# A change to a kernel

A Trainium2 kernel in raw Bass. Each change is traced through the code before it is run; then its result is given, and at the end why.

## The inputs

From the reference program:

~~~python
kernel_name = 'mk_xattn_ffn_d4_seqx_r8_3784f4'
~~~

The reference program's inputs, by name, type and shape:

~~~text
x: float32 [8, 256, 128]
ctx_1024: float32 [8, 512, 128]
fside_BxS2_0: float32 [8, 512]
mask_Bx1xSxS2_ik0: int32 [8, 1, 256, 512]
mask_BxS2_bf1: bool [8, 512]
L0_ffn_router_w: float32 [16, 128]
L0_ffn_router_b: float32 [16]
L0_ffn_w1: float32 [512, 128]
L0_ffn_b1: float32 [512]
L0_ffn_w2: float32 [128, 512]
L0_ffn_b2: float32 [128]
L1_xattn_Wv: float32 [128, 128]
L1_xattn_Wk: float32 [128, 128]
L1_xattn_Wq: float32 [128, 128]
L1_xattn_Wo: float32 [128, 128]
L1_xattn_bo: float32 [128]
L1_ffn_norm1_w: float32 [128]
L1_ffn_w1: float32 [512, 128]
L1_ffn_act_scale: float32 [1]
L1_ffn_act_bias: float32 [1]
L1_ffn_norm2_w: float32 [512]
L1_ffn_w2: float32 [128, 512]
L2_xattn_Wq: float32 [1024, 128]
L2_xattn_Wkv: float32 [2048, 128]
L2_xattn_Wout: float32 [128, 1024]
L2_xattn_b_out: float32 [128]
L2_ffn_wqkv: float32 [2, 128, 1536]
L2_ffn_q_scale: float32 [2, 64]
L2_ffn_k_scale: float32 [2, 64]
L2_ffn_wo: float32 [2, 512, 128]
L2_ffn_ln_g: float32 [2, 128]
L2_ffn_ln_b: float32 [2, 128]
L2_ffn_w1: float32 [2, 128, 682]
L2_ffn_b1: float32 [2, 682]
L2_ffn_w2: float32 [2, 341, 128]
L2_ffn_b2: float32 [2, 128]
L3_xattn_wq: float32 [128, 128]
L3_xattn_bq: float32 [128]
L3_xattn_wk: float32 [128, 128]
L3_xattn_bk: float32 [128]
L3_xattn_wv: float32 [128, 128]
L3_xattn_bv: float32 [128]
L3_xattn_wo: float32 [128, 128]
L3_xattn_bo: float32 [128]
L3_ffn_clip_x: float32 [1]
L3_ffn_clip_down: float32 [1]
L3_ffn_w_gate: float32 [352, 128]
L3_ffn_w_up: float32 [352, 128]
L3_ffn_w_down: float32 [128, 352]
~~~

## The kernel

This version passes the check below. Parts that the changes do not touch are left out, as marked.

~~~python
import numpy as np
import concourse.bass as bass
from concourse import mybir
from contextlib import ExitStack
F32 = mybir.dt.float32
BF16 = mybir.dt.bfloat16
I32 = mybir.dt.int32
U8 = mybir.dt.uint8
ACT = mybir.ActivationFunctionType
ALU = mybir.AluOpType
AX = mybir.AxisListType
P = 128
B = 8
D = 128
S = 256
KV = 512
TPB = S // P
CPB = KV // P
# ... lines 19 to 22 left out
BLK = 32
# ... lines 24 to 27 left out
        self.sem = ctx.enter_context(nc.semaphore(name))
        self.before = 0
    def after(self, n):
        return self.sem, n + self.before
# ... lines 32 to 60 left out
class Machine:
    def __init__(self, nc, ctx, dram):
# ... lines 63 to 120 left out
        self.s_drained = [sig("s_drained_even"), sig("s_drained_odd")]
# ... lines 122 to 172 left out
def sbuf(m, ctx, name, shape, dt=F32):
    return ctx.enter_context(m.nc.sbuf_tensor(name, shape, dt))
def psum(m, ctx, name, shape, dt=F32):
# ... lines 176 to 218 left out
class Norm:
# ... lines 220 to 228 left out
    def vector(self, dve, b, u, src):
        self.moments(dve, b, src)
        self.scale(dve, b, u, src)
# ... lines 232 to 242 left out
    def scale(self, dve, b, u, src):
# ... lines 244 to 259 left out
def l0_cross_attention(m):
    nc, d, x, k = m.nc, m.dram, m.x, m.consts
    with ExitStack() as ctx:
        sb = lambda name, shape, dt=F32: sbuf(m, ctx, f"{name}_l0x", shape, dt)
        norm = Norm(m, ctx, NT, "l0x", buffers=1)
        ctxT = sb("ctxT", [P, (B + 1) * KV])
        rows = sb("rows", [P, (B + 1) * CPB, D])
# ... lines 267 to 274 left out
        s_ps = [psum(m, ctx, f"s_ps{j}_l0x", [P, KV]) for j in range(TPB)]
        t_ps = [psum(m, ctx, f"t_ps{j}_l0x", [P, KV]) for j in range(TPB)]
        y_ps = [psum(m, ctx, f"y_ps{u}_l0x", [P, TPB * D]) for u in range(2)]
        with nc.Block() as block:
            @block.sync
            def _(sp):
                for b in range(B + 1):
# ... lines 282 to 284 left out
                    sp.dma_start(rows[:, b * CPB:(b + 1) * CPB, :], d["ctx"][b * KV:(b + 1) * KV, :].rearrange("(c p) d -> p c d", p=P))\
# ... lines 286 to 293 left out
            def _(dve):
                norm.vector(dve, 0, 0, lambda j: x[:, j, :])
                def find_max(b, u, j):
                    dve.wait_ge(*m.scores_ready.after(TPB * b + j + 1))
                    dve.tensor_reduce(nmax[:, u, j:j + 1], s_ps[j][:], AX.X, ALU.max, negate=True).then_inc(m.max_ready.sem, 1)
# ... lines 299 to 318 left out
            def _(act):
                turn_all(m, None, act, ring, first, None, xnT)
                def exponential(b, u, j):
                    act.wait_ge(*m.max_ready.after(TPB * b + j + 1))
                    act.activation(probs[j][:], s_ps[j][:], ACT.Exp, bias=nmax[:, u, j:j + 1],
# ... lines 324 to 338 left out
            def _(pe):
                turn_all(m, pe, None, ring, first, norm.xn[0], None)
                def scores(i, u, j):
# ... lines 342 to 344 left out
                    pe.matmul(s_ps[j][:], xs[u][:, j * P:(j + 1) * P], ctxT[:, bass.ds(b * KV, KV)], start=True, stop=True)\
# ... lines 346 to 349 left out
                with pe.Fori(0, PAIRS) as i:
                    for u in range(2):
# ... lines 352 to 361 left out
                        for j in range(TPB):
                            pe.wait_ge(*m.turned_copied.after(TPB * b + j + 1))
                            for c in range(CPB):
                                ins = pe.matmul(y_ps[u][:, j * D:(j + 1) * D], pT[j][:, c, :], rows[:, bass.ds(CPB * b + c, 1), :],
# ... lines 366 to 389 left out
def l0_block_ffn(m):
# ... lines 391 to 395 left out
    NB, TOP, HC = 16, 4, 4
    LOW, CHOSEN = -3.0e38, 3.0e38
    T, BT = B * S, 512
    STEPS, TS = T // BT, BT // P
    with ExitStack() as ctx:
        sb = lambda name, shape, dt=F32: sbuf(m, ctx, f"{name}_l0f", shape, dt)
# ... lines 402 to 558 left out
class FirstKeys:
    STACK = [(0, 0, 0), (8, 0, 1), (16, 1, 0), (24, 1, 1), (32, 0, 2), (40, 2, 0)]
    def __init__(self, m, tag, biased):
        self.held = ExitStack()
        sb = lambda name, shape, dt=F32: sbuf(m, self.held, f"{name}_{tag}_first", shape, dt)
# ... lines 564 to 568 left out
        self.kT = [sb(f"kT{b}", [P, HEADS // 2, KV], BF16) for b in range(2)]
# ... lines 570 to 592 left out
    def move(self, sp):
# ... lines 594 to 597 left out
        for b in range(2):
            if b == 0:
                sp.wait_ge(*self.ones_set)
                for kT in self.kT:
                    for r in (self.ones_row, 64 + self.ones_row):
                        sp.dma_start(kT[r:r + 3, :, :], self.ones[:].unsqueeze(1).to_broadcast([3, HEADS // 2, KV]))\
                            .then_inc(m.first_keys_landed[0].sem, 16)
            sp.wait_ge(*self.split[b])
            for w in range(2):
                for row, _, of_k in self.STACK:
                    sp.dma_start(self.kT[b][64 * w + row:64 * w + row + HD, :, :], self.split_of[b][64 * w:64 * w + 64, of_k, 0:KV])\
                        .then_inc(m.first_keys_landed[b].sem, 16)
            if self.key_bias is not None:
                if b == 0:
                    sp.wait_ge(*self.bias_there)
                for w in range(2):
                    sp.dma_start(self.kT[b][64 * w + 48:64 * w + 51, :, :],
# ... lines 615 to 652 left out
def pair_attention(m, tag, wq, wk, wv, wo, bo, bq=None, bk=None, bv=None, mask=None, mask_t=None, key_bias=None, follow=None):
    nc, d, x, k = m.nc, m.dram, m.x, m.consts
    HD, PP = D // HEADS, HEADS // 2
    T = B * PP
    LEAD = 7
    NST, NV = 3, 2
    biased, masked = key_bias is not None, mask is not None
# ... lines 660 to 683 left out
    with ExitStack() as ctx:
        sb = lambda name, shape, dt=F32: sbuf(m, ctx, f"{name}_{tag}", shape, dt)
        st, mv = sb("st", [P, B, TPB, 6]), sb("mv", [P, B, TPB, 2])
        ve, rs = sb("ve", [P, B, TPB]), sb("rs", [P, B, TPB])
        xn = [sb(f"xn{u}", [P, TPB, D]) for u in range(2)]
        xnT = [sb(f"xnT{u}", [P, S]) for u in range(2)]
        wq_s, wv_s, wo_s, bo_s = sb("wq", [P, P]), sb("wv", [P, P]), sb("wo", [P, D]), sb("bo", [1, D])
        ctxT = sb("ctxT", [P, (B - 2) * KV])
        q_all = sb("q_all", [P, S])
        wk_s, k_all, rest, parts, zero = first.wk, first.k_all[:, 0, :], first.rest, first.parts, first.zero
        kT = first.kT + [sb("kT2", [P, PP, KV], BF16)]
# ... lines 695 to 701 stand in the diff
        mT = [sb(f"mT{u}", [24, S], BF16) for u in range(2)]
        if biased:
            halves = [t[:, 4 // n * u:4 // n * (u + 1), :] for t, n in ((m.first_pairs.kT, 1), (m.first_pairs.v, 2)) for u in range(2)]
            pT = [t.rearrange("p a n -> p (a n)").rearrange("p (w c s) -> p w c s", w=2, c=CPB) for t in halves]
            o = [t[:].rearrange("p (g s) -> p g s", g=4) for t in (m.first_pairs.wk, m.first_pairs.wv)]
        else:
            pT = [sb(f"pT{u}", [P, 2, CPB, S]) for u in range(4)]
            o = [sb(f"o{u}", [P, 4, S]) for u in range(2)]
        inv = sb("inv", [P, TPB, HEADS])
        on, onT = sb("on", [P, TPB, D]), sb("onT", [P, S])
        if bq is not None:
            bq_s, bk_s, bv_s, bv_all = sb("bq", [P, 1]), first.bk, sb("bv", [P, 1]), sb("bv_all", [P, P])
        if masked:
            mask_i = [sb(f"mask_i{u}", [P, TPB, KV], I32) for u in range(2)]
            maskT_i = [sb(f"maskT_i{u}", [P, CPB, S], I32) for u in range(2)]
            mask_b = [sb(f"mask_b{u}", [P, TPB, KV], BF16) for u in range(2)]
            maskT_b = [sb(f"maskT_b{u}", [P, CPB, S], BF16) for u in range(2)]
            maskR_b = [sb(f"maskR_b{u}", [P, CPB, S], BF16) for u in range(2)]
        if biased:
            kb_rows = first.kb_rows
        st_ps = [psum(m, ctx, f"st_ps{n}_{tag}", [P, 2, 512]) for n in range(2)]
# ... lines 723 to 728 stand in the diff
        is_drained = lambda job, b, j: m.misc_drained.after(number[job, b, j] + 1)
        CTX_PARTS = [range(2, 3), range(3, 5), range(5, B)]
        ctx_landed = lambda b: [m.ctx_landed[n].after(16) for n, part in enumerate(CTX_PARTS) if b in part][0]
        ctx_of = lambda b: ctxT[:, (b - 2) * KV:(b - 1) * KV] if b >= 2 else first.ctxT[:, b * KV:(b + 1) * KV]
        landed = lambda sems, b, per: sems[b % len(sems)].after(per * (b // len(sems) + 1))
        QUERIES = 16 * 2 * len(STACK)
        ONES = [2 * biased, 2 * biased, 2 + 2 * biased]
        stack_landed = lambda b: m.stack_landed[b % NST].after(STACKED * (b // NST + (b % NST == 2)) + (QUERIES if b % NST < 2 else 0) + 16 * ONES[b % NST])
        split = split_parts
        def split_k(eng, step, at):
            split(eng, step, at, k_all, lambda r: parts[:, r, 0:KV], rest[:, 0:KV], zero[:], m.k_split)
        def split_q(eng, step, at):
            split(eng, step, at, q_all[:], lambda r: parts[:, r, KV:], rest[:, KV:], zero[:, 0:S], m.q_split)
        with nc.Block() as block:
            @block.sync
            def _(sp):
# ... lines 745 to 754 left out
                def turn_mask_t(b):
                    sp.wait_ge(*m.mask_t_ready.after(b + 1))
                    for lo, hi, to in ((BLK, P, 0), (0, BLK, P - BLK)):
                        sp.dma_start(maskR_b[b % 2][to:to + hi - lo, :, :], maskT_b[b % 2][lo:hi, :, :])\
                            .then_inc(m.mask_r_landed[b % 2].sem, 16)
                def stack_k(b, w):
                    if w == 0:
                        sp.wait_ge(*m.k_split.after(b - 1))
                        if b >= NST:
                            sp.wait_ge(*m.st_filled.after(2 * PP * (b - NST + 1)))
                    for row, _, of_k in STACK:
                        sp.dma_start(kT[b % NST][64 * w + row:64 * w + row + HD, :, :], parts[64 * w:64 * w + 64, of_k, 0:KV])\
                            .then_inc(m.stack_landed[b % NST].sem, 16)
                    if biased:
                        sp.dma_start(kT[b % NST][64 * w + 48:64 * w + 51, :, :],
                                     kb_rows[3 * b:3 * b + 3, :].unsqueeze(1).to_broadcast([3, PP, KV]))\
                            .then_inc(m.stack_landed[b % NST].sem, 16)
                def stack_q(b, w):
                    if w == 0:
                        sp.wait_ge(*m.q_split.after(b + 1))
                    for row, of_q, _ in STACK:
                        sp.dma_start(q[b % NST][64 * w + row:64 * w + row + HD, :, :], parts[64 * w:64 * w + 64, of_q, KV:])\
                            .then_inc(m.stack_landed[b % NST].sem, 16)
                def set_ones(n):
                    for w in range(2):
                        if n == 2:
                            sp.dma_start(kT[n][64 * w + R1:64 * w + R2, :, :], first.ones[:].unsqueeze(1).to_broadcast([3, PP, KV]))\
# ... lines 782 to 785 left out
                def move_max(b, half):
                    n = 2 * b + half
                    sp.wait_ge(*is_drained(MX, b, half))
                    for w in range(2):
                        sp.dma_start(q[b % NST][64 * w + R1:64 * w + R2, 4 * half:4 * half + 4, :], mT[n % 2][12 * w:12 * w + 12, :])\
# ... lines 791 to 794 left out
                if masked:
# ... lines 796 to 806 left out
                if masked:
# ... lines 808 to 813 left out
                if masked:
                    load_mask_t(1)
                set_ones(2)
                if masked:
# ... lines 818 to 822 left out
                for b in range(2, B):
                    if masked:
# ... lines 825 to 834 left out
                    if masked:
                        turn_mask_t(b - 1)
                    move_max(b - 1, 0)
                if masked:
# ... lines 839 to 841 left out
                if masked:
# ... lines 843 to 846 left out
            def _(pool):
# ... lines 848 to 852 left out
                def convert_mask(b):
                    pool.wait_ge(*landed(m.mask_landed, b, 16))
                    if b >= 2:
                        for n in range(2):
                            pool.wait_ge(*m.s_drained[n].after(2 * PP * (b - 1)))
                    pool.tensor_scalar(mask_b[b % 2][:], mask_i[b % 2][:], 0.0, MASKED, ALU.is_equal, ALU.mult).then_inc(m.mask_ready.sem, 1)
# ... lines 859 to 877 left out
                def add_bias(b):
# ... lines 879 to 881 left out
                    rows = x[:, TPB * b:TPB * (b + 1), :]
                    pool.tensor_tensor(rows, rows, bo_all[:].unsqueeze(1).to_broadcast([P, TPB, D]), ALU.add).then_inc(m.bias_added.sem, 1)
                def split_max(b, half):
                    n = 2 * b + half
                    for u in range(2):
                        pool.wait_ge(*m.s_drained[u].after(8 * (n + 1)))
# ... lines 888 to 894 left out
                if masked:
# ... lines 896 to 904 left out
                if masked:
                    convert_mask_t(0)
                order = []
                for b in range(B):
# ... lines 909 to 911 left out
                    if masked and b >= 1:
# ... lines 913 to 915 left out
                if follow is not None:
                    order += [(8 * b + 15.6, follow.power, (pool, b)) for b in range(B if biased else B - 1)]
                    if masked:
# ... lines 919 to 922 left out
            def _(dve):
# ... lines 924 to 931 left out
                def scale(b):
                    dve.wait_ge(*m.row_rstd.after(min(b, 2) + 1))
                    if b >= 2:
                        dve.wait_ge(*is_filled(XT, b - 2, 0))
                    for j in range(TPB):
                        dve.tensor_scalar(xn[b % 2][:, j, :], x[:, TPB * b + j, :], mv[:, b, j, 0:1], rs[:, b, j:j + 1],
                                          ALU.subtract, ALU.mult).then_inc(m.normed.sem, 1)
                def maximum(t, j, w):
                    b, p = divmod(t, PP)
                    half = t // 4
                    if (j, w) == (0, 0) and t % 4 == 0 and half >= 2:
                        dve.wait_ge(*m.max_split.after(half - 1))
                    if masked and (j, w) == (0, 0) and p == 0:
                        dve.wait_ge(*m.mask_ready.after(b + 1))
# ... lines 946 to 955 stand in the diff
                    dve.reciprocal(inv[:, j, :], heads[:, :, HD]).then_inc(m.sums_inverted.sem, 1)
                    dve.wait_ge(*m.sums_inverted.after(TPB * b + j + 1))
                    dve.tensor_tensor(on[:, j, :].rearrange("p (h e) -> p h e", e=HD), heads[:, :, 0:HD],
                                      inv[:, j, :].unsqueeze(2).to_broadcast([P, HEADS, HD]), ALU.mult).then_inc(m.misc_drained.sem, 1)
                def add_output(b):
                    dve.wait_ge(*is_filled(OUT, b, 0))
                    dve.wait_ge(*m.bias_added.after(b + 1))
                    rows = x[:, TPB * b:TPB * (b + 1), :]
                    dve.tensor_tensor(rows, misc[:, 0:S].rearrange("p (t e) -> p t e", e=D), rows, ALU.add).then_inc(m.misc_drained.sem, 1)
                moments(0, 1)
                scale(0)
# ... lines 967 to 972 left out
                scale(1)
# ... lines 974 to 977 left out
                for t in range(-LEAD, LAST_SLOT + 1):
                    for j in range(2):
                        if t + LEAD < T:
                            for w in range(2):
                                maximum(t + LEAD, j, w)
# ... lines 983 to 987 left out
                        if j == 1 and t % 8 == 5 and 2 <= (t + 19) // 8 < B:
                            scale((t + 19) // 8)
# ... lines 990 to 1001 left out
            def _(act):
                def exponential(t, j):
# ... lines 1004 to 1006 left out
                    act.activation(pT[t % 4][:, :, 2 * j:2 * j + 2, :].rearrange("p w c t -> p w (c t)"), st_ps[j][:], ACT.Exp)\
# ... lines 1008 to 1014 left out
                def drain(job, b, half):
# ... lines 1016 to 1019 left out
                    if job == Q:
                        if b >= 1:
                            act.wait_ge(*m.q_split.after(b))
                        if bq is None:
                            act.activation(q_all[:], misc[:, 0:S], ACT.Copy, scale=SC).then_inc(drained, 1)
                        else:
                            act.wait_ge(*m.ready_made.after(1))
                            act.activation(q_all[:], misc[:, 0:S], ACT.Identity, bias=bq_s[:, 0:1], scale=SC).then_inc(drained, 1)
# ... lines 1028 to 1055 left out
                for t in range(-LEAD, LAST_SLOT + 1):
# ... lines 1057 to 1066 left out
            def _(pe):
                def fill(job, b, half):
# ... lines 1069 to 1093 left out
                    if job == OT:
                        pe.wait_ge(*m.pv_copied.after(4 * (b + 1)))
                        for g in range(4):
                            ins = pe.transpose(misc[:, g * P:(g + 1) * P], o[b % 2][:, g, half * P:(half + 1) * P], k["ident"])
                    if job == ONT:
                        pe.wait_ge(*is_drained(OT, b, 1))
                        for j in range(TPB):
                            ins = pe.transpose(misc[:, j * P:(j + 1) * P], on[:, j, :], k["ident"])
                    if job == OUT:
                        for j in range(TPB):
                            ins = pe.matmul(misc[:, j * D:(j + 1) * D], onT[:, j * P:(j + 1) * P], wo_s[:], start=True, stop=True)
# ... lines 1105 to 1110 stand in the diff
                        pe.wait_ge(*m.mask_t_ready.after(b + 1))
                        pe.wait_ge(*landed(m.mask_r_landed, b, 32))
                    for i in range(P // BLK):
                        of = slice(BLK * i, BLK * (i + 1))
                        for w, mask_of in enumerate((maskT_b, maskR_b)):
                            to = (i + w) % (P // BLK) * BLK
                            pe.matmul(st_ps[j][to:to + BLK, w, :], k["ident_bf"][of, of],
# ... lines 1118 to 1123 stand in the diff
                        pe.wait_ge(*landed(m.max_moved, 2 * b + p // 4, 32))
                    for e in range(2):
                        c = 2 * j + e
                        for w in heads:
                            rows = slice(64 * w, 64 * w + R2)
                            ins = pe.matmul(st_ps[j][:, w, e * S:(e + 1) * S], kT[b % NST][rows, p, c * P:(c + 1) * P], q[b % NST][rows, p, :],
                                            start=not masked, stop=not masked or e == 1)
                    if len(heads) == 2 or heads[0] != FIRST_TURNED:
                        ins.then_inc(m.st_filled.sem, 1)
                def scores(t, j, heads=(0, 1)):
                    b, p = divmod(t, PP)
                    if p == 0 and j == 0 and heads[0] == 0:
                        pe.wait_ge(*stack_landed(b))
# ... lines 1137 to 1146 stand in the diff
                    pe.wait_ge(*m.exp_done.after(2 * (2 * group + 1) + c // 2 + 1))
                    if c == 0:
                        if group:
                            pe.wait_ge(*m.pv_copied.after(group))
                        if g == 0:
                            pe.wait_ge(*is_drained(V, b, 0))
                    for hh in range(4):
                        ins = pe.matmul(pv_ps[32 * hh:32 * hh + 32, 0:S], v[b % NV][:, c, (4 * g + hh) * 32:(4 * g + hh + 1) * 32],
                                        pT[(2 * group + hh // 2) % 4][:, hh % 2, c, :], start=(c == 0), stop=(c == CPB - 1))
                    if c == CPB - 1:
# ... lines 1157 to 1167 left out
                for t in range(-LEAD, LAST_SLOT + 1):
                    for j in range(2):
                        if masked and 0 <= t < T:
                            mask_scores(t, j)
                        for w in range(2):
                            if t + LEAD < T:
                                scores(t + LEAD, j, (w,))
# ... lines 1175 to 1180 left out
        for s, n in ((m.loaded, NLOAD), (m.qk_loaded, NQK), (m.row_stats, NT), (m.row_moments, NT), (m.var_eps, 3), (m.row_rstd, 3),
# ... lines 1182 to 1184 left out
                     (m.mask_ready, B if masked else 0), (m.mask_t_ready, B if masked else 0),
                     (m.s_filled[0], 2 * T), (m.s_filled[1], 2 * T), (m.s_drained[0], 2 * T), (m.s_drained[1], 2 * T),
# ... lines 1187 to 1192 left out
        for n, s in enumerate(m.stack_landed):
            s.before += STACKED * len(range(n, B, NST)) - (STACKED - QUERIES if n < 2 else 0) + 16 * ONES[n]
        if masked:
# ... lines 1196 to 1202 left out
class FirstPairs:
    def __init__(self, m):
        self.held = ExitStack()
        sb = lambda name, shape, dt=F32: sbuf(m, self.held, f"{name}_l2x_first", shape, dt)
        self.m, self.width = m, HEADS * 64
        self.kT = sb("kT", [P, HEADS // 2, KV])
        self.JOBS = 2 * self.width // P
    def extend(self):
        sb = lambda name, shape, dt=F32: sbuf(self.m, self.held, f"{name}_l2x_first", shape, dt)
# ... lines 1212 to 1234 left out
    def place(self, n):
        if n < self.JOBS // 2:
            return self.kT[:, n, :]
# ... lines 1238 to 1243 left out
class FirstBits:
    EPS_NORM, EPS_Q, QMAX = 1e-8, 1e-5, 127.0
    def __init__(self, m, pairs):
        self.m = m
        flat = pairs.kT[:].rearrange("p a n -> p (a n)")
# ... lines 1249 to 1254 left out
        self.xn, self.junk = [cut(TPB * D).rearrange("p (t d) -> p t d", d=D) for _ in range(2)]
# ... lines 1256 to 1273 left out
    def vector(self, dve, b, offset):
# ... lines 1275 to 1297 left out
        if offset == 10:
            for j in range(TPB):
                dve.tensor_tensor_reduce(out=self.junk[:, j, :], in0=self.xn[:, j, :], in1=self.xn[:, j, :], scale=1.0, scalar=0.0, op0=ALU.mult,
                                         op1=ALU.add, accum_out=self.ss[:, t0 + j:t0 + j + 1]).then_inc(m.bits_summed.sem, 1)
        if offset == 12:
# ... lines 1303 to 1305 left out
            dve.tensor_reduce(self.am[:, cols], self.r, AX.X, ALU.max, apply_absolute_value=True).then_inc(m.bits_step.sem, 1)
# ... lines 1307 to 1334 left out
class FirstLocal:
    SHIFT, TURN, QK, V = 0, 1, 2, 2 + 2 * TPB
    JOBS = V + TPB
    def __init__(self, m, pairs):
        NH, HD = 8, 64
        self.held = ExitStack()
        sb = lambda name, shape, dt=F32: sbuf(m, self.held, f"{name}_l2a_first", shape, dt)
# ... lines 1342 to 1351 left out
        self.qk, self.own = parts(pairs.kT, 0), parts(pairs.kT, 4)
# ... lines 1353 to 1421 left out
    def sum_squares(self, dve, j):
        m, NH = self.m, self.NH
        dve.wait_ge(*m.local_squared.after(j + 1))
        dve.tensor_reduce(self.ss[:, j, :], self.sq[j].rearrange("p (h e) -> p h e", e=self.HD), AX.X, ALU.add).then_inc(m.local_summed.sem, 1)
        dve.wait_ge(*m.local_summed.after(j + 1))
        dve.tensor_scalar(self.ssc[:, j * 2 * NH:(j + 1) * 2 * NH], self.ss[:, j, :], 1e-24, None, ALU.max).then_inc(m.local_squares_ready.sem, 1)
    def rotate(self, dve, j, empty):
# ... lines 1429 to 1433 left out
        for w in range(2):
            for hf in range(2):
                to, of = slice(32 * hf, 32 * hf + 32), slice(32 - 32 * hf, 64 - 32 * hf)
                dve.tensor_tensor(self.other[j][:, w, :, to], self.qk[:, j, w, :, of], self.tb[:, w, j, to].unsqueeze(1).to_broadcast([P, NH, 32]),
# ... lines 1438 to 1453 left out
def wide_attention(m):
# ... lines 1455 to 1459 left out
    ROUNDS = 2
# ... lines 1461 to 1467 left out
    NQ, NV = NG // 2, 2 * CPB
# ... lines 1469 to 1486 left out
    before = [(XT, 0, 0), (Q, 0, 0), (Q, 0, 1)]
# ... lines 1488 to 1491 left out
    with ExitStack() as ctx:
        sb = lambda name, shape, dt=F32: sbuf(m, ctx, f"{name}_l2x", shape, dt)
# ... lines 1494 to 1504 left out
        q, kT, v = sb("q", [P, NG, S]), first.kT, first.values
        mask_b = [sb(f"mask_b{u}", [P, KV], BF16) for u in range(2)]
# ... lines 1507 to 1516 left out
        s_ps = [psum(m, ctx, f"s_ps{n}_l2x", [P, KV]) for n in range(2)]
        pv_ps = psum(m, ctx, "pv_ps_l2x", [P, NC, 512])
        spare = lambda b, s: b == 0 and s < QB and s % 2 == 1
        score_bank = lambda b, s, w: pv_ps[:, w, :] if spare(b, s) else s_ps[w][:]
# ... lines 1521 to 1534 left out
        with nc.Block() as block:
# ... lines 1536 to 1549 left out
            def _(pool):
# ... lines 1551 to 1553 left out
                def add_bias(b):
                    pool.wait_ge(*m.normed.after(TPB * (b + 1)))
                    rows = x[:, TPB * b:TPB * (b + 1), :]
                    pool.tensor_tensor(rows, rows, bo[:].unsqueeze(1).to_broadcast([P, TPB, D]), ALU.add).then_inc(m.bias_added.sem, 1)
# ... lines 1558 to 1583 left out
            def _(dve):
# ... lines 1585 to 1592 left out
                def scale(b):
# ... lines 1594 to 1599 left out
                def convert_mask(b):
                    if b >= 2:
                        dve.wait_ge(*m.max_ready.after(UNITS * (b - 1)))
                    dve.tensor_scalar(mask_b[b % 2][:], key_u8[:, b * KV:(b + 1) * KV], 0.0, -1e30, ALU.is_equal, ALU.mult)\
                        .then_inc(m.mask_ready.sem, 1)
                def maxima(b, s):
                    if s == 0:
                        dve.wait_ge(*m.mask_ready.after(b + 1))
                    for w in range(2):
# ... lines 1609 to 1612 left out
                        dve.tensor_tensor_reduce(out=probs[n % 4][:], in0=score_bank(b, s, w), in1=mask_b[b % 2][:], scale=-1.0, scalar=3e38,
# ... lines 1614 to 1629 left out
                def normalise_outputs(n):
                    rows = o[:, NC * (n % ROUNDS):NC * (n % ROUNDS + 1), :]
                    dve.wait_ge(*m.inv_copied.after(n + 1))
                    dve.tensor_tensor(rows, pv_ps[:, :, 0:S], rows, ALU.mult).then_inc(m.pv_copied.sem, 1)
                def drain(job):
                    f, b, j = job
                    if f == OUT:
                        dve.wait_ge(*m.bias_added.after(b + 1))
                        dve.wait_ge(*full(job))
                        rows = x[:, TPB * b + j, :]
                        dve.tensor_tensor(rows, bank(job)[:, 0:D], rows, ALU.add).then_inc(drains(job), 1)
# ... lines 1641 to 1657 left out
                scale(0)
# ... lines 1659 to 1663 left out
                scale(1)
                for b in range(B):
                    for s in range(STEPS):
# ... lines 1667 to 1682 left out
                        if s == 10 and b + 2 < B:
                            scale(b + 2)
# ... lines 1685 to 1705 left out
            def _(act):
                def drain(job):
# ... lines 1708 to 1713 left out
                    if f == Q:
                        ins = act.activation(q[:, 2 * n:2 * n + 2, :].rearrange("p g s -> p (g s)"), bank(job)[:], ACT.Copy, scale=hd ** -0.5)
                    if f == K:
                        ins = act.activation(kT[:, n, :], bank(job)[:], ACT.Copy)
# ... lines 1718 to 1724 left out
                def exponentials(b, s):
# ... lines 1726 to 1728 left out
                    for w in range(2):
                        n = 2 * s + w
                        act.wait_ge(*m.max_ready.after(UNITS * b + n + 1))
                        act.activation(probs[n % 4][:], probs[n % 4][:], ACT.Exp, bias=nmax[:, b % 2, n:n + 1], scale=-1.0,
# ... lines 1733 to 1755 left out
            def _(pe):
# ... lines 1757 to 1794 left out
                def scores(b, s):
# ... lines 1796 to 1801 left out
                    for w in range(2):
                        rows = slice(hd * w, hd * (w + 1))
                        for c in range(NC):
                            g = NC * r + c
                            ins = pe.matmul(score_bank(b, s, w)[BLK * c:BLK * (c + 1), :], q[rows, g, BLK * qb:BLK * (qb + 1)], kT[rows, g, :],
# ... lines 1807 to 1861 left out
class FirstQuant:
    I, QMAX = 352, 127.0
    ROWS = [min(P, 352 - c * P) for c in range(-(-352 // P))]
    NC, LAST = len(ROWS), ROWS[-1]
    def __init__(self, m):
        local, NC, I = m.local, self.NC, self.I
# ... lines 1868 to 1892 left out
    def vector(self, dve, b, offset):
# ... lines 1894 to 1910 left out
        if offset == 8:
            dve.wait_ge(*m.out_normed.after(t0 + TPB))
            dve.tensor_reduce(self.peaks[:, b:b + 1], self.xn[:, cols, :].rearrange("p t d -> p (t d)"), AX.X, ALU.max,
# ... lines 1914 to 1916 left out
    def weights(self, dve, part):
        m, w, wd, NC, LAST, QMAX = self.m, self.w, self.wd, self.NC, self.LAST, self.QMAX
        wscale, dscale = self.wscale, self.dscale
        rows = lambda n, c: w[0:self.ROWS[c], n, c, :]
        step = m.quant_step
        if part == 0:
# ... lines 1923 to 1925 left out
            dve.tensor_reduce(wscale[:, :, 0:NC - 1], w[:, :, 0:NC - 1, :], AX.X, ALU.max, apply_absolute_value=True).then_inc(step.sem, 1)
        if part == 1:
            dve.tensor_reduce(wscale[0:LAST, :, NC - 1], w[0:LAST, :, NC - 1, :], AX.X, ALU.max, apply_absolute_value=True).then_inc(step.sem, 1)
        if part == 2:
            dve.tensor_reduce(dscale, wd, AX.X, ALU.max, apply_absolute_value=True).then_inc(step.sem, 1)
# ... lines 1931 to 1938 left out
        if 5 <= part < 5 + NC:
# ... lines 1940 to 1942 left out
            for n in range(2):
                r = self.ROWS[c]
                dve.tensor_scalar(rows(n, c), rows(n, c), self.winv[0:r, n, c:c + 1], MAGIC, ALU.mult, ALU.add).then_inc(step.sem, 1)
        if part == 5 + NC:
            dve.tensor_scalar(wd, wd, self.dinv, MAGIC, ALU.mult, ALU.add).then_inc(step.sem, 1)
        if 6 + NC <= part < 6 + 2 * NC:
# ... lines 1949 to 1951 left out
            for n in range(2):
                r = self.ROWS[c]
                dve.tensor_scalar(self.wq[0:r, n, c, :], rows(n, c), MAGIC, QMAX, ALU.subtract, ALU.min).then_inc(m.quant_ready.sem, 1)
# ... lines 1955 to 1974 left out
def l1_bit_ffn(m):
    nc, d, x, k = m.nc, m.dram, m.x, m.consts
    H = 512
    HC = H // P
    STEPS = 4
    TS = NT // STEPS
# ... lines 1981 to 1983 left out
    with ExitStack() as ctx:
        sb = lambda name, shape, dt=F32: sbuf(m, ctx, f"{name}_l1f", shape, dt)
# ... lines 1986 to 1991 left out
        junk = sb("junk", [P, TS, H])
# ... lines 1993 to 2007 left out
        with nc.Block() as block:
# ... lines 2009 to 2019 left out
            def _(pool):
                bits.power(pool, B - 1)
                bits.square_power(pool, B - 1)
                for i in range(STEPS):
                    rows = slice(TS * i, TS * (i + 1))
                    pool.wait_ge(*m.squares_ready.after(i + 1))
                    pool.tensor_tensor(rr[:, rows], ms[:, rows], k["minus_half"][:, 0:TS], ALU.pow).then_inc(m.powers_ready.sem, 1)
            @block.vector
            def _(dve):
                def quantise_hidden(i):
                    at = SETUP + ROW_STEPS * i
                    rows = slice(TS * i, TS * (i + 1))
                    r, small = hr[:, rows, :], lambda s: s[:, rows]
                    dve.wait_ge(*m.h_squared.after(i + 1))
                    dve.tensor_scalar(r, h[:, rows, :], gain[:, 0:1], offset[:, 0:1], ALU.mult, ALU.add).then_inc(m.step.sem, 1)
# ... lines 2035 to 2039 left out
                    dve.tensor_reduce(small(am), r, AX.X, ALU.max, apply_absolute_value=True).then_inc(m.step.sem, 1)
# ... lines 2041 to 2054 left out
                    dve.tensor_scalar(hq[:, rows, :], r, MAGIC, QMAX, ALU.subtract, ALU.min).then_inc(m.hidden_quantised.sem, 1)
# ... lines 2056 to 2065 left out
                dve.tensor_reduce(wsum[:], w, AX.X, ALU.add, apply_absolute_value=True).then_inc(m.ready_made.sem, 1)
# ... lines 2067 to 2095 left out
            def _(act):
# ... lines 2097 to 2099 left out
                def square_hidden(i):
# ... lines 2101 to 2103 left out
                    for j in range(TS * i, TS * (i + 1)):
                        n = number["hidden", j]
                        act.wait_ge(*m.filled[n % TS].after(n // TS + 1))
                        act.activation(h[:, j, :], ring[n % TS][:], ACT.Relu, scale=cc_x[:, j:j + 1]).then_inc(m.drained[n % TS].sem, 1)
# ... lines 2108 to 2111 left out
                    rows = h[:, TS * i:TS * (i + 1), :]
                    act.activation(rows, rows, ACT.Square).then_inc(m.h_squared.sem, 1)
                    act.wait_ge(*m.h_squared.after(i + 1))
                    act.sem_inc(m.passed.sem, 1)
                    for j in range(TS):
                        t = TS * i + j
                        act.activation(junk[:, j, :], h[:, t, :], ACT.Square, scale=gain[:, 0:1], bias=offset[:, 0:1],
# ... lines 2119 to 2240 left out
def local_attention(m, layer):
    nc, d, x, k = m.nc, m.dram, m.x, m.consts
    NH, HD = 8, 64
    INNER = NH * HD
    NG = NH // 2
# ... lines 2246 to 2265 left out
    with ExitStack() as ctx:
        sb = lambda name, shape, dt=F32: sbuf(m, ctx, f"{name}_l2a{layer}", shape, dt)
# ... lines 2268 to 2274 left out
        kT = [sb(f"kT{u}", [P, NG, S]) for u in range(2)]
# ... lines 2276 to 2288 left out
        s_ps = [psum(m, ctx, f"s_ps{w}_l2a{layer}", [P, 512]) for w in range(2)]
# ... lines 2290 to 2299 left out
        def other_half(eng, j, w):
            for hf in range(2):
                to, of = slice(32 * hf, 32 * hf + 32), slice(32 - 32 * hf, 64 - 32 * hf)
                eng.tensor_tensor(other[j][:, w, :, to], qk[:, j, w, :, of], tb[:, w, j, to].unsqueeze(1).to_broadcast([P, NH, 32]),
                                  ALU.mult).then_inc(m.rotated.sem, 1)
        with nc.Block() as block:
# ... lines 2306 to 2336 left out
            def _(dve):
                dve.tensor_copy(hb[:, 2 * TPB:, 0:D // 2], x[:, 2 * TPB:, 0:D // 2]).then_inc(m.unshifted.sem, 1)
                def sum_squares(b, j):
                    dve.wait_ge(*m.h_squared.after(TPB * b + j + 1))
                    dve.tensor_reduce(ss[:, j, :], sq[j].rearrange("p (h e) -> p h e", e=HD), AX.X, ALU.add)\
# ... lines 2342 to 2353 left out
                def maxima(b, h, w):
                    dve.wait_ge(*m.scores_ready.after(4 * b + 2 * h + w + 1))
                    dve.sem_inc(m.passed.sem, 1)
                    for n in range(HALF):
                        of = cols(h, n)
                        dve.tensor_tensor_reduce(out=probs[h][:, w, n, of], in0=s_ps[w][:, n * SPAN + of.start:n * SPAN + of.stop],
                                                 in1=k["band"][:, of], scale=-1.0, scalar=3e38, op0=ALU.add, op1=ALU.min,
# ... lines 2361 to 2373 left out
                def add_outputs(b, rows):
                    dve.wait_ge(*m.out_filled.after(b + 1))
                    dve.tensor_tensor(rows, out_ps.rearrange("p (t d) -> p t d", d=D), rows, ALU.add).then_inc(m.out_added.sem, 1)
# ... lines 2377 to 2404 left out
                for j in range(TPB):
                    rows = m.y_padded[:, TPB * B + j, :]
                    dve.wait_ge(*m.out_filled.after(B + 1 + j))
                    dve.tensor_tensor(rows, ring.banks[j][:, 0:D], rows, ALU.add).then_inc(m.out_added.sem, 1)
            @block.scalar
            def _(act):
# ... lines 2411 to 2414 left out
                def power(b, j):
# ... lines 2416 to 2419 left out
                    act.activation(rn[:, of], logs[:, of], ACT.Exp, scale=-0.5).then_inc(m.powers_ready.sem, 1)
                def drain(i, u, f, at, unused=False):
# ... lines 2422 to 2429 left out
                    elif f < V:
                        j, w = divmod(f - TURN, 2)
                        to = (q, kT)[w][1 - u][:, :, j * P:(j + 1) * P]
                        act.activation(to, ring.bank(*at[1:])[:].rearrange("p (g t) -> p g t", t=P), ACT.Copy).then_inc(ring.drains(*at[1:]), 1)
# ... lines 2434 to 2437 left out
                def exponentials(b, h, w):
                    for n in range(HALF):
                        act.wait_ge(*m.max_ready.after(unit(b, h, w, n + 1)))
                        act.activation(probs[h][:, w, n, cols(h, n)], probs[h][:, w, n, cols(h, n)], ACT.Exp, bias=nmax[:, h, w, n:n + 1],
                                       scale=-1.0, accum_out=sums[:, h, w, n:n + 1]).then_inc(m.probs_ready.sem, 1)
# ... lines 2443 to 2507 left out
            def _(pe):
# ... lines 2509 to 2534 left out
                def scores(b, u, h):
                    pe.sem_inc(m.passed.sem, 1)
                    for w in range(2):
                        rows = slice(HD * w, HD * (w + 1))
                        for n in range(HALF):
                            qb, of = HALF * h + n, cols(h, n)
                            for c in range(NG):
                                ins = pe.matmul(s_ps[w][BLK * c:BLK * (c + 1), n * SPAN + of.start:n * SPAN + of.stop],
                                                q[u][rows, c, BLK * qb:BLK * (qb + 1)], kT[u][rows, c, keys(h, n)], start=True, stop=True)
                        ins.then_inc(m.scores_ready.sem, 1)
                def outputs(b, u):
# ... lines 2546 to 2548 left out
                    for kb in key_order:
                        n = min(BACK + 1, NQ - kb)
                        for c in range(NG):
                            for w in range(2):
# ... lines 2553 to 2555 left out
                                to = pv_ps[HD * w:HD * (w + 1), c, BLK * kb:BLK * (kb + n)].rearrange("p (s t) -> p s t", t=BLK)
                                ins = pe.matmul(to, v[u][BLK * c:BLK * (c + 1), kb, HD * w:HD * (w + 1)], of, start=(kb == 0), stop=(kb == key_order[-1]))
                    ins.then_inc(m.pv_done.sem, 1)
                def last_outputs(b, u, h):
# ... lines 2560 to 2565 left out
                    for kb in LAST_KEYS[h]:
                        qs = [qb for qb in queries if kb <= qb <= kb + BACK]
                        for c in range(NG):
                            for w in range(2):
# ... lines 2570 to 2572 left out
                                to = pv_ps[HD * w:HD * (w + 1), c, BLK * qs[0]:BLK * (qs[-1] + 1)].rearrange("p (s t) -> p s t", t=BLK)
                                ins = pe.matmul(to, v[u][BLK * c:BLK * (c + 1), kb, HD * w:HD * (w + 1)],
# ... lines 2575 to 2610 left out
                def attend(i, u, left=2):
# ... lines 2612 to 2637 left out
                    else:
                        stay_awake(m, pe, unused_ps, 5)
                        last_outputs(b, u, 0)
                        stay_awake(m, pe, s_ps[0][:], 3)
                        last_outputs(b, u, 1)
                        stay_awake(m, pe, s_ps[0][:], 2)
# ... lines 2644 to 2659 left out
def gelu_ffn(m, layer, total=None):
# ... lines 2661 to 2666 left out
    ROWS = [min(P, HID - c * P) for c in range(-(-HID // P))]
    NC = len(ROWS)
    T, BT = B * S, 512
    NB, TB = T // BT, BT // P
    RING = 4
    half = D // 2
    with ExitStack() as ctx:
        sb = lambda name, shape, dt=F32: sbuf(m, ctx, f"{name}_l2f{layer}", shape, dt)
# ... lines 2675 to 2706 left out
        with nc.Block() as block:
# ... lines 2708 to 2735 left out
            def _(dve):
# ... lines 2737 to 2746 left out
                def scale(i):
# ... lines 2748 to 2770 left out
                for i in range(2):
                    moments(i)
                    scale(i)
                dve.wait_ge(*m.loaded.after(16 * (3 + 2 * NC)))
                for i in range(NB):
# ... lines 2776 to 2781 left out
                    if i + 2 < NB:
                        scale(i + 2)
# ... lines 2784 to 2803 left out
            def _(act):
                def copy_turned(i):
                    act.wait_ge(*m.x_turned.after(i + 1))
                    act.activation(hT[:, cols(i)], turn_ps[i % 2][:], ACT.Identity, bias=lb[:, 0:1], scale=lg[:, 0:1])\
# ... lines 2808 to 2918 left out
def l3_quantised_ffn(m):
    nc, d, x, k = m.nc, m.dram, m.x, m.consts
    quant = m.first_quant
    I, ROWS, NC, LAST, QMAX = quant.I, quant.ROWS, quant.NC, quant.LAST, quant.QMAX
    T, BT = B * S, 512
    NB, TB = T // BT, BT // P
    with ExitStack() as ctx:
        sb = lambda name, shape, dt=F32: sbuf(m, ctx, f"{name}_l3f", shape, dt)
# ... lines 2927 to 2930 left out
        tops, top, peak, scale = sb("tops", [P, NB]), sb("top", [P, 2]), sb("peak", [1, 2]), sb("scale", [P, 2])
# ... lines 2932 to 2941 left out
        with nc.Block() as block:
# ... lines 2943 to 2951 left out
            def _(dve):
                def find_scale(n, src, at):
                    dve.tensor_reduce(top[:, n:n + 1], src, AX.X, ALU.max).then_inc(m.row_max.sem, 1)
                    dve.wait_ge(*m.max_turned.after(n + 1))
                    dve.tensor_reduce(peak[0:1, n:n + 1], max_banks[n][0:1, 0:P], AX.X, ALU.max).then_inc(m.max_found.sem, 1)
                    dve.wait_ge(*m.max_spread.after(n + 1))
                    dve.wait_ge(*m.act_step.after(1))
                    dve.tensor_scalar(scale[:, n:n + 1], max_banks[n][:, P:P + 1], sig[:, n:n + 1], 1.0 / QMAX, ALU.mult, ALU.mult)\
                        .then_inc(m.step.sem, 1)
                    dve.wait_ge(*m.step.after(at + 1))
                    dve.reciprocal(inv[:, n:n + 1], scale[:, n:n + 1]).then_inc(m.step.sem, 1)
                    dve.wait_ge(*m.step.after(at + 2))
                def quantise(n):
                    rows = slice(TB * n, TB * (n + 1))
                    flat = xn[:, rows, :].rearrange("p t d -> p (t d)")
# ... lines 2967 to 2971 left out
                    dve.tensor_scalar(xq[:, rows, :].rearrange("p t d -> p (t d)"), flat, MAGIC, None, ALU.subtract).then_inc(m.x_quantised.sem, 1)
# ... lines 2973 to 2977 left out
                def block_peak(n):
                    dve.wait_ge(*m.hidden_ready.after(NC * (n + 1)))
                    dve.tensor_reduce(tops[:, n:n + 1], hT[:, n].rearrange("p c t -> p (c t)"), AX.X, ALU.max, apply_absolute_value=True)\
# ... lines 2981 to 2997 left out
                dve.tensor_scalar(hscale[:], wscale, scale[:, 0:1], None, ALU.mult).then_inc(m.scales_ready.sem, 1)
# ... lines 2999 to 3009 left out
                dve.tensor_scalar(dB[:], d_bank[:, 0:D], scale[:, 1:2], None, ALU.mult).then_inc(m.step.sem, 1)
# ... lines 3011 to 3019 left out
            def _(act):
                act.activation(sig[:], quant.clips, ACT.Sigmoid).then_inc(m.act_step.sem, 1)
                act.activation(hT[LAST:P, :, NC - 1, :], k["ones"][LAST:P, 0:1].unsqueeze(1).to_broadcast([P - LAST, NB, BT]), ACT.Copy, scale=0.0)\
# ... lines 3023 to 3040 left out
                for n in range(NB):
                    for c, r in enumerate(ROWS):
# ... lines 3043 to 3045 left out
                        act.activation(gate[c][0:r, :], g_ps[c][0:r, :], ACT.Silu, scale=hscale[0:r, 0, c:c + 1])\
# ... lines 3047 to 3128 left out
def shape_constants():
# ... lines 3130 to 3154 left out
    scale = (base[None, :] ** power[:, None]).astype(f)
    scale = np.concatenate([scale, scale], -1)
    sign = np.concatenate([-np.ones(32, f), np.ones(32, f)])
    tables = {"rot_qa": 8 * np.cos(freqs) * scale, "rot_qb": 8 * np.sin(freqs) * scale * sign,
              "rot_ka": np.cos(freqs) / scale, "rot_kb": np.sin(freqs) / scale * sign}
# ... lines 3160 to 3203 left out
~~~

## The check

Each version is built for the chip and then run in the instruction-level simulator with its race detector on. The run must end, and the outputs must be finite and agree with the reference within bounds. A version can fail by a data race, a semaphore race, a deadlock, NaN or inf, wrong values, a read of memory that it has not written, or a refusal by the build. The simulator fills memory that was never written with NaN and refuses most reads of bytes that still belong to an earlier tile. The race detector takes semaphore waits and drains, with what follows from them, as order. Queue order serves between TensorE's matmuls and transposes, except in the row-tile case below; on another engine it does not order a compute instruction's write after an earlier compute instruction's read, whatever the distance. It also counts as data races, when nothing orders them, two engines on one PSUM bank and 32-partition quadrant, reads included; two matmuls from different row tiles of one tiling mode into one bank and quadrant; and two Pool instructions in which different Q7 cores both read or both write the same 16 partitions, the cores being counted from each operand's start partition. A wait on an engine's compute instruction covers its earlier compute instructions. Most reads of SBUF or PSUM bytes last written under another tensor's name are refused, padding included.

## Change 1, to the kernel above

~~~diff
--- before.py
+++ after.py
@@ -695,7 +695,7 @@
         q = [sb(f"q{u}", [P, PP, S], BF16) for u in range(NST)]
         bo_all = sb("bo_all", [P, D])
         v = [sb(f"v{u}", [P, CPB, HEADS * 32]) for u in range(NV)]
-        junk = [sb(f"junk{u}", [P, KV], BF16) for u in range(2)]
+        junk = [sb(f"junk{u}", [P, KV], BF16) for u in range(4 if masked else 0)]
         nmax = [sb(f"nmax{u}", [P, TPB, 2, 4]) for u in range(2)]
         mrest = sb("mrest", [P, TPB, 2, 4])
         mparts = sb("mparts", [P, TPB, 2, 3, 4], BF16)
@@ -723,6 +723,8 @@
         s_ps = [psum(m, ctx, f"s_ps{n}_{tag}", [P, KV]) for n in range(2)]
         pv_ps = psum(m, ctx, f"pv_ps_{tag}", [P, 512])
         misc = psum(m, ctx, f"misc_{tag}", [P, 512])
+        score_bank = lambda t, j, w: st_ps[1][:, w, :] if t < LEAD and j else s_ps[w][:]
+        last_reader = lambda t, j: 2 * t + j - (t < LEAD)
         NQK = 16 + (16 if bq is not None else 0)
         NLOAD = 48 + (16 if bq is not None else 0)
         is_filled = lambda job, b, j: m.misc_filled.after(number[job, b, j] + 1)
@@ -946,10 +948,10 @@
                     dve.wait_ge(*m.s_filled[w].after(2 * t + j + 1))
                     to = nmax[half % 2][:, j, w, p % 4:p % 4 + 1]
                     if masked:
-                        dve.tensor_tensor_reduce(out=junk[w][:], in0=s_ps[w][:], in1=mask_b[b % 2][:, j, :], scale=-1.0, scalar=3e38,
+                        dve.tensor_tensor_reduce(out=junk[2 * j + w][:], in0=score_bank(t, j, w), in1=mask_b[b % 2][:, j, :], scale=-1.0, scalar=3e38,
                                                  op0=ALU.add, op1=ALU.min, accum_out=to).then_inc(m.s_drained[w].sem, 1)
                     else:
-                        dve.tensor_reduce(to, s_ps[w][:], AX.X, ALU.max, negate=True).then_inc(m.s_drained[w].sem, 1)
+                        dve.tensor_reduce(to, score_bank(t, j, w), AX.X, ALU.max, negate=True).then_inc(m.s_drained[w].sem, 1)
                 def normalise(b, j):
                     heads = misc[:].rearrange("p (h w) -> p h w", w=32)
                     dve.wait_ge(*is_filled(OT, b, j))
@@ -1105,6 +1107,9 @@
                     ins.then_inc(m.misc_filled.sem, 1)
                 def mask_scores(t, j):
                     b, p = divmod(t, PP)
+                    if t == 0:
+                        for w in range(2):
+                            pe.wait_ge(*m.s_drained[w].after(2 * LEAD))
                     if t >= 1:
                         pe.wait_ge(*m.exp_done.after(2 * t + j - 1))
                     if p == 0 and j == 0:
@@ -1118,6 +1123,9 @@
                                       mask_of[b % 2][of, 2 * j:2 * j + 2, :].rearrange("p c t -> p (c t)"), start=True, stop=False)
                 def transposed_scores(t, j, heads=(0, 1)):
                     b, p = divmod(t, PP)
+                    if t == 0:
+                        for w in range(2):
+                            pe.wait_ge(*m.s_drained[w].after(2 * LEAD))
                     if t >= 1 and heads[0] == FIRST_TURNED and not masked:
                         pe.wait_ge(*m.exp_done.after(2 * t + j - 1))
                     if j == 0 and p % 4 == 0 and heads[0] == FIRST_TURNED:
@@ -1137,10 +1145,10 @@
                         if b < 2:
                             pe.wait_ge(*first.landed[b])
                     for w in heads:
-                        if 2 * t + j >= 1:
-                            pe.wait_ge(*m.s_drained[w].after(2 * t + j))
+                        if last_reader(t, j):
+                            pe.wait_ge(*m.s_drained[w].after(last_reader(t, j)))
                         rows = slice(64 * w, 64 * w + R1)
-                        pe.matmul(s_ps[w][:], q[b % NST][rows, p, j * P:(j + 1) * P], kT[b % NST][rows, p, :], start=True, stop=True)\
+                        pe.matmul(score_bank(t, j, w), q[b % NST][rows, p, j * P:(j + 1) * P], kT[b % NST][rows, p, :], start=True, stop=True)\
                             .then_inc(m.s_filled[w].sem, 1)
                 def outputs(group, c):
                     b, g = divmod(group, 4)
~~~

### Trace

1. The hunks in order.
 - `junk`: from two `[P, KV]` BF16 tiles to four if `masked`, else none.
 - New `score_bank(t, j, w)` (half `w` of `st_ps[1]` for `t < LEAD and j`, else `s_ps[w]`) and `last_reader(t, j) = 2 * t + j - (t < LEAD)`.
 - `maximum`: reads `score_bank` and writes `junk[2 * j + w]`, or `nmax` only.
 - `mask_scores`: at `t == 0`, waits `s_drained[w].after(2 * LEAD)` for both `w`.
 - `transposed_scores`: the same waits at `t == 0`.
 - `scores`: waits on `last_reader` where it is nonzero, then writes `score_bank`.

2. Shapes and engines. `st_ps[n]` is `[P, 2, 512]` fp32, so `st_ps[1][:, w, :]` is 2048 bytes per partition, one bank. `s_ps[w]` is `[P, 512]`, also one bank. Banks in use: 4 for `st_ps`, 2 for `s_ps`, 1 each for `pv_ps` and `misc`, 8 in all and none added. The matmul output stays within one bank, and N = 512. The DVE op has one PSUM tensor input, with `mask_b` in SBUF, and its BF16 output goes to SBUF. These operands are legal by the Trainium skill's PSUM page. The DVE reads st bytes under the name `st_ps`, the same name the matmul writes.

3. Scores before slot 0, by hand, with LEAD = 7. The PE loop at t = -7..-1 issues scores(0..6). Values are relative to `before`.
 - (0,0): `s_ps`, `last_reader` = 0 + 0 - 1 = -1.
 - (0,1): `st_ps[1]`, value 0, no wait.
 - (1,0): `s_ps`, wait 1, which is the drain of (0,0).
 - (1,1): `st_ps[1]`, wait 2, the drain of (0,1).
 - (3,0): wait 5, the drain of (2,0), whose number is 2*2+0+1 = 5.
 - (6,1): wait 12, the drain of (5,1).
 - (7,0): back on `s_ps`, wait 14. The last reader (6,0) is number 13, so it is covered.
 - (7,1): wait 15, the drain of (7,0).
 - The last, (T-1,1): wait 2T-1, the drain of (T-1,0).
 So every reuse of a bank follows its last reader.

4. Does the -1 matter? The guard was `if 2 * t + j >= 1:` and is now `if last_reader(t, j):`. Python treats -1 as true, so (0,0) emits `pe.wait_ge(*m.s_drained[w].after(-1))`. `after` returns `n + self.before`. If an earlier layer used the semaphore, the value is before-1, already passed. If `before` is still 0, the immediate is -1. Against a count of 0, `0 >= -1` holds arithmetically, so nothing blocks if the value is kept signed. Whether an earlier call has raised `before`, and whether the builder accepts a negative immediate, is not in the printed lines, and the Trainium skill does not say. An unsigned encoding would refuse or hang. This stays an open risk, with no failure derived from it.

5. Does DVE still meet its inputs? `maximum` waits `s_filled[w].after(2 * t + j + 1)`. Scores are issued in order (t,0),(t,1), one increment each per `w`, so (t,1) is number 2t+2. An early increment of (0,1) cannot stand in for (0,0): the TensorE page says matmuls complete in program order. Each wait therefore identifies its matmul.

6. Junk write after write. Formerly the fill wait chained each DVE write after the previous drain. Now (0,1,w) can begin without proof that (0,0,w) completed. The tiles are `junk[w]` and `junk[2 + w]`, which are disjoint. (1,0,w) reuses `junk[w]`: it waits fill 3, and PE issued that after drain 1, so the chain orders it. (1,1,w) reuses `junk[2+w]` after drain 2. At (7,0) the previous user (6,0) is 13 and the PE wait is 14. At (7,1) the previous user (6,1) is 14 and the PE wait is 15. With only two tiles this would have raced; four close it. Unmasked code writes no junk in `maximum`; other uses of the name lie in left-out lines, if any.

7. The `nmax` columns. Each (j, w, p % 4) has its own column in `nmax[half % 2]`. Reuse two halves later waits `max_split.after(half - 1)`, unchanged. `split_max` waits `s_drained[u].after(8 * (n + 1))`: 4 slots times 2 is 8 per half, still right because increments arrive in DVE order. `convert_mask` waits `2 * PP * (b - 1)`, untouched.

8. Handing `st_ps[1]` over. The last borrower is (6,1), drain 14 in each `s_drained[w]`. Masked: `mask_scores(0, 0)` is issued at loop t = 0 and waits both for 14, before any st write. Its 32-row-tile matmuls into `st_ps[1]` at j = 1 come later, after the same waits. Both halves are covered because both `w` are waited. Unmasked: `transposed_scores(0, ...)` waits both for 14 before its matmul. ACT reads st only from slot 0 on, after `st_filled`.

9. Row tiles and collisions. Borrowed scores with w = 0 use rows from 0 and bank half 0; w = 1 uses rows from 64 and half 1. The two row tiles never share a bank. The 32-row mask matmuls meet these banks only after the drains, which prove the score matmuls complete. While DVE reads `s_ps[w]` for (t,0), PE writes `st_ps[1]`, a different bank. Other PE users of `st_ps` before slot 0, if any, would be in left-out lines.

10. Accumulation bits. Borrowed scores use `start=True, stop=True` and leave bits set. At j = 1 the mask matmuls write every quadrant with `start=True` over 512 columns, clearing then setting. The later `start=not masked` matmuls add onto the mask. Unmasked ones start afresh. No stale score enters.

11. Can the wait for 14 deadlock? Fill 14 comes from scores(6,1), issued in PE loop t = -1, ahead of the slot 0 wait. DVE reaches `maximum(6, 1, w)` in its own t = -1. Its half is 1, so `max_split` is not required. The printed `scale` condition needs `t % 8 == 5` and b >= 2. At t = -3, -3 % 8 = 5 and (16)//8 = 2, so `scale(2)` runs. It needs `is_filled(XT, 0, 0)` and `row_rstd`, neither of which depends on slot 0 of transposed scores as far as printed. No cycle appears.

12. Space. Masked grows by 2 × 1024 bytes per partition and unmasked shrinks by 2048. The total cannot be formed from the printed lines.

13. Weighing. Bank reuse, junk reuse, the hand-over and the accumulation bits all close. The riskiest new access is the write of `st_ps[1]` at slot 0 after DVE's borrowed reads, closed by `pe.wait_ge(*m.s_drained[w].after(2 * LEAD))`. Residual risks are the wait value of -1 in step 4, which would show as a build refusal, and the 2 KiB of masked growth. Neither is shown to fail, so a pass is the likelier forecast.

Verdict before the run: it passes the check (chance of passing: 68 in 100).

### Result

The version passed the check. It also gave the right result on a Trainium2 chip.

## Why change 1 passed

A near version failed with a data race:

~~~text
RaceCondition: Single-core race (core 0)
WRITE(junk0_l1x) without proper synchronization with prior op WRITE(junk0_l1x) which is DVE instruction #260, but this WRITE is only synchronized with DVE instructions through #258.
[cut]
~~~

From that version to this one:

~~~diff
--- before.py
+++ after.py
@@ -696,5 +696,5 @@
         bo_all = sb("bo_all", [P, D])
         v = [sb(f"v{u}", [P, CPB, HEADS * 32]) for u in range(NV)]
-        junk = [sb(f"junk{u}", [P, KV], BF16) for u in range(2)]
+        junk = [sb(f"junk{u}", [P, KV], BF16) for u in range(4 if masked else 0)]
         nmax = [sb(f"nmax{u}", [P, TPB, 2, 4]) for u in range(2)]
         mrest = sb("mrest", [P, TPB, 2, 4])
@@ -949,5 +949,5 @@
                     to = nmax[half % 2][:, j, w, p % 4:p % 4 + 1]
                     if masked:
-                        dve.tensor_tensor_reduce(out=junk[w][:], in0=score_bank(t, j, w), in1=mask_b[b % 2][:, j, :], scale=-1.0, scalar=3e38,
+                        dve.tensor_tensor_reduce(out=junk[2 * j + w][:], in0=score_bank(t, j, w), in1=mask_b[b % 2][:, j, :], scale=-1.0, scalar=3e38,
                                                  op0=ALU.add, op1=ALU.min, accum_out=to).then_inc(m.s_drained[w].sem, 1)
                     else:
~~~

The weakest place is the scratch output `junk` in masked `maximum`. Before LEAD, `score_bank` alternates by `j`, so `scores(t, 1)` waits only for `last_reader`. For (1,1) that is 2 + 1 - 1 = 2, the drain of (0,1). The drain of (1,0) is number 3, and nothing makes (1,1) wait for it.

With `junk[w]`, (1,0) and (1,1) write the same tile, so two DVE writes lack an order. The near version reports this: a WRITE of `junk0_l1x` against the prior WRITE #260, with order only through #258. The likely pair is (t,0) and (t,1) with w = 0 and t below LEAD. In that pair #260 is (t,0,0).

`out=junk[2 * j + w][:]` with four tiles gives each `j` its own scratch. The previous user of a tile is then (t-1,j), number 2(t-1)+j+1 = 2t+j-1. That is exactly `last_reader` before LEAD, and one below it afterwards. PE waits for that count before the matmul whose `s_filled` the DVE awaits, so every reuse is ordered.

The deciding rule comes from the check and the message: DVE writes to the same bytes need a wait or an explicit drain, or what follows from one, to order them.

The trace in hindsight. The forecast was right. Step 6 decided it: it named the reuse that two tiles would break and closed it for four with the right counts, 1, 2, 13 against 14, and 14 against 15. The counts in step 3 also recount correctly. 

The result settles the doubt in step 4 for this kernel: the wait on `after(-1)` neither stopped the build nor blocked. As the value of `before` is not printed, it does not show whether a negative immediate was ever built. It also settles the space doubt of step 12; the growth is 2 × 1024 bytes per partition when masked. Steps 9 and 11 leaned partly on left-out lines for other PE users of `st_ps` and for the `XT` and `row_rstd` chain. The simulator pass found no race or deadlock there, and the chip gave the right result.

To carry over. When score banks are doubled so that a wait moves from the last drain to an older one, check every scratch output of the draining instructions too: its tile must rotate with the bank, or a wait or an explicit drain must order the writes to it, because the shorter wait no longer orders writes to a shared one.
